# A change to a kernel

A Trainium2 kernel in raw Bass. Each change is traced through the code before it is run; then its result is given, and at the end why.

## The inputs

From the reference program:

~~~python
kernel_name = 'mk_xattn_ffn_d1_seqx_r4_7d5f06'
~~~

The reference program's inputs, by name, type and shape:

~~~text
x: float32 [32, 256, 256]
ctx_1024: float32 [32, 256, 256]
mask_BxS2_bf0: bool [32, 256]
L0_xattn_Wq: float32 [256, 1024]
L0_xattn_Wk: float32 [256, 1024]
L0_xattn_Wv: float32 [256, 1024]
L0_xattn_Wo: float32 [1024, 256]
L0_xattn_bo: float32 [256]
L0_ffn_router_w: float32 [32, 256]
L0_ffn_router_b: float32 [32]
L0_ffn_weights1: float32 [32, 256, 64]
L0_ffn_bias1: float32 [32, 64]
L0_ffn_weights2: float32 [32, 64, 256]
L0_ffn_bias2: float32 [32, 256]
~~~

## The kernel

This version passes the check below. Parts that the changes do not touch are left out, as marked.

~~~python
import numpy as np
import concourse.bass as bass
import concourse.mybir as mybir
F32 = mybir.dt.float32
F32R = mybir.dt.float32r
BF16 = mybir.dt.bfloat16
I32 = mybir.dt.int32
U32 = mybir.dt.uint32
U8 = mybir.dt.uint8
ALU = mybir.AluOpType
ACT = mybir.ActivationFunctionType
AX = mybir.AxisListType
B, N, D, H, DH = 32, 256, 256, 16, 64
INNER = H * DH
E, FH_ = 32, 64
PAIRS = H // 2
STEPS = B * PAIRS
TOK = B * N
PAGE = 128
PAGES = (TOK - (E - 1) + PAGE - 1) // PAGE + (E - 1)
ROW = 260
C_MEAN, C_RSTD, C_ID, C_EXP = 256, 257, 258, 259
GRP = 5
NRT, NFW, NFX, NFO = 24, 3, 4, 8
NFH = 3
NGRP = PAGES // GRP
PRE0 = -(-(E + 1) // GRP)
ROUND = 1.5 * 2.0 ** 23 * PAGE
WARM = 15
PG = 15
FLT_MAX = float(np.finfo(np.float32).max)
EPS = 1e-5
ITEMS = [("v", 1, 0), ("xT", 0, 1), ("v", 2, 0), ("v", 3, 0), None, ("v", 0, 1), None, ("x2T", 0, -1)]
AHEAD = 3
SPLIT_ROWS = B - 2
K_LG = 16
SLOTS = 3
NXR = 3
FIRST, LAST = -13, STEPS + 20
def later(b):
    return 4 if b < SPLIT_ROWS - 1 else 2 if b < SPLIT_ROWS else 0
def items_of(i):
    row, k = i // PAIRS, i % PAIRS
    out = []
    if 0 <= i + AHEAD < STEPS:
        out.append(("qk", (i + AHEAD) // PAIRS, (i + AHEAD) % PAIRS))
    if i == -1:
        out.append(("v", 0, 0))
    elif ITEMS[k] and i != -3:
        kind, idx, ahead = ITEMS[k]
        out.append((kind, row + ahead, idx))
    out += [("lg", b, 0) for b in range(B) if i == PAIRS * b + K_LG + later(b)]
    return [it for it in out if 0 <= it[1] < B]
def attention_ffn_kernel(nc, x, ctx, mask, wq, wk, wv, wo, bo, rwt, rb, w1, w2, b1, out):
# ... lines 55 to 59 left out
    seq = {it: n for n, it in enumerate(order)}
    with ExitStack() as c:
        def sb(name, shape, dt=F32):
            return c.enter_context(nc.sbuf_tensor(name, shape, dt))
        def sem(name):
            return c.enter_context(nc.semaphore(name))
        pages = nc.dram_tensor("pages", [PAGES * PAGE, ROW], F32, kind="Internal").ap()
        pages_g = pages.rearrange("(g p) c -> p g c", p=128)
        with nc.sbuf_tensor("wqkv", [128, 6, 2, INNER], F32R) as WW:
            W = {n: [WW[:, 2 * k + part, :, :] for part in range(2)] for k, n in enumerate("qkv")}
        EW = sb("ew", [128, E, 2 * FH_ + D])
        WO = (sb("woh", [128, PAIRS, D], F32R), sb("wol", [128, PAIRS, D], F32R))
        RWT = sb("rwt", [128, 2, E])
        RB = sb("rb", [128, 2, E])
        BO = sb("bo", [128, 2, D])
# ... lines 75 to 82 left out
        X = sb("x", [128, 2, 2, D])
        CT = sb("ct", [128, 2, 2, N])
        XBO = sb("xbo", [128, 2, 2, D])
        XH = sb("xh", [128, 2, D])
        XT = (sb("xth", [128, 2, 2, N], F32R), sb("xtl", [128, 2, 2, N], F32R))
        CTT = (sb("ctth", [128, 2, 2, N], F32R), sb("cttl", [128, 2, 2, N], F32R))
        QK = sb("qk", [128, SLOTS, 4, N], F32R)
        HD = sb("hd", [128, SLOTS, 2, 3, N], F32R)
        KD = sb("kd", [128, SLOTS, N], F32R)
        V = sb("v", [128, 2, 2, INNER])
        PBT = sb("pbt", [128, 5, 2, 386])
        PB, PT = [PBT[:, n, :, :] for n in (0, 1, 4)], PBT[:, 2:4, :, :]
        OR = sb("or", [128, 2, 516])
        mean = sb("mean", [128, 128])
        OT = (sb("oth", [128, 4, N], F32R), sb("otl", [128, 4, N], F32R))
        MK = sb("mk", [128, 2, N], U8)
        MF = sb("mf", [128, N])
        M = sb("m", [128, 2, 384])
        DG = sb("dg", [128, 2, 128])
# ... lines 102 to 107 left out
        XR = sb("xr", [128, NXR, 2, ROW])
        XX = sb("xx", [128, 2, 2, D])
        XH2, X2T = XX[:, 0, :, :], XX[:, 1, :, :]
        LG = sb("lg", [128, 2, E])
        LS = sb("ls", [128, 2, E])
        X2P = sb("x2p", [128, 3, 2, N], BF16)
        RWP = sb("rwp", [128, 2, 3, E], BF16)
# ... lines 115 to 118 left out
        OH = sb("oh", [128, 2, E], BF16)
        RK = sb("rk", [128, 2, E])
# ... lines 121 to 134 left out
        def parts(a, n, count, at=0):
            return [a[:, at + j * n:at + (j + 1) * n] for j in range(count)]
        RT = parts(v_flat, ROW, 15) + parts(pbt_flat, ROW, NRT - 15)
        FX = parts(xx_flat, D, 4)
        FXT, FHT = parts(x_flat, D, 2), parts(x_flat, 128, NFH, 2 * D)
        FW = parts(ct_flat, 3 * FH_, NFW)
        B1 = xbo_flat[:, 0:E]
        FO = [MF[:, :], OR[:, 0, 0:D], DG[:, :, :].rearrange("p j n -> p (j n)")] + parts(M[:, :, :].rearrange("p j n -> p (j n)"), D, 3) + parts(XH[:, :, :].rearrange("p t d -> p (t d)"), D, 2)
        PIECES = [("q", 0, 128), ("k", 0, 128), ("q", 128, 512), ("k", 128, 512), ("v", 0, 512), ("q", 512, 1024), ("k", 512, 1024),
                  ("v", 512, 1024), ("o", 0, 4), ("o", 4, 8)]
        STG = [v_flat[:, 0:256], v_flat[:, 256:512], v_flat[:, 512:1280], v_flat[:, 1280:2048], pbt_flat[:, 0:1024], xr_flat[:, 0:1024],
               xx_flat[:, :], pbt_flat[:, 1544:2568], v_flat[:, 2048:3072], v_flat[:, 3072:4096]]
        def piece(k, part):
            n, c0, c1 = PIECES[k]
            if n == "o":
                return STG[k].rearrange("p (c n) -> p c n", n=D), WO[part][:, c0:c1, :]
            return STG[k].rearrange("p (c n) -> p c n", c=2), W[n][part][:, :, c0:c1]
        PS = c.enter_context(nc.psum_tensor("ps", [128, 8, 512], F32))
        B_S, B_PT, B_O, B_WO, B_IT = 0, 2, 4, 5, 6
        B_H, B_Y = 2, 4
        SCORES = ((B_S, 0, 0, 0), (B_S, 128, 1, 0), (B_S, N, 0, 1), (B_S + 1, 0, 1, 1))
        RKP = PS[:, B_O, 400:400 + 3 * E]
        l_w = [sem(f"l_w{k}") for k in range(len(PIECES))]
        l_qk = [sem(f"l_qk{j}") for j in range(SLOTS)]
        l_c = [sem(f"l_c{j}") for j in range(5)]
        l_x, l_ct, l_mk = ([sem(f"{n}{j}") for j in range(2)] for n in ("l_x", "l_ct", "l_mk"))
        l_pre = [sem(f"l_pre{k}") for k in range(NGRP - PRE0 + 1)]
        w_lo = [sem(f"w_lo{k}") for k in range(len(PIECES))]
        p_s, p_it, p_pt, p_pv, p_wo, p_rk = (sem(n) for n in ("p_s", "p_it", "p_pt", "p_pv", "p_wo", "p_rk"))
        a_w, a_ex, a_pt, a_oh, a_xt, a_ct, a_qk, a_v, a_x2t = (
            sem(n) for n in ("a_w", "a_ex", "a_pt", "a_oh", "a_xt", "a_ct", "a_qk", "a_v", "a_x2t"))
        (v_c, v_mx, v_rc, v_pn, v_xt, v_st, v_xh, v_dg, v_x2, v_s2, v_xh2, v_lg, v_oh, v_cn, v_pg, v_ad, v_t, v_ql, v_m8, v_mi, v_ex, v_ls) = (
            sem(n) for n in ("v_c", "v_mx", "v_rc", "v_pn", "v_xt", "v_st", "v_xh", "v_dg", "v_x2", "v_s2", "v_xh2",
                             "v_lg", "v_oh", "v_cn", "v_pg", "v_ad", "v_t", "v_ql", "v_m8", "v_mi", "v_ex", "v_ls"))
        g_c, g_rs, g_xb, g_m, g_r2, g_id, g_t, g_kd, g_ct, g_rw, g_p, g_fx, g_oh, g_ol = (
            sem(n) for n in ("g_c", "g_rs", "g_xb", "g_m", "g_r2", "g_id", "g_t", "g_kd", "g_ct", "g_rw", "g_p", "g_fx", "g_oh", "g_ol"))
        g_sc = [[sem(f"g_sc{j}{t}") for t in range(2)] for j in range(NXR)]
        f_rt = [sem(f"f_rt{j}") for j in range(NRT)]
        f_w = [sem(f"f_w{j}") for j in range(3)]
        f_o = [sem(f"f_o{j}") for j in range(NFO)]
        fv_x, fp_t, fa_t, fa_w, fp_h, fa_h, fp_y, fv_o, fv_1 = (
            sem(n) for n in ("fv_x", "fp_t", "fa_t", "fa_w", "fp_h", "fa_h", "fp_y", "fv_o", "fv_1"))
        def flat(a):
            return a.rearrange("p c n -> p (c n)")
        def bank_of(it):
            return B_IT + seq[it] % 2
        def step_of(b, k):
            return PAIRS * b + k + (later(b) if k >= K_LG else 0)
        def row_at(i, k):
            for b in range(B):
                if step_of(b, k) == i:
                    return b
        def first_row_of(g):
            return max(0, -(-(GRP * g - E) // 2))
        def fill_step(g):
            return 2 * g + 4 if g < PRE0 else PAIRS * first_row_of(g) + 8
        SPLITS = {-8: (0, 1), -7: (2,), -6: (3,), -2: (4,), -1: (5, 6), 0: (7,), 2: (8,), 4: (9,)}
        DVE_SPLITS = 5
        K_ST1, K_RS1, K_XH = -12, -9, -8
        K_LOAD, K_CT, K_M, K_DG, K_XB = -16, -8, -6, -1, -3
        K_X2, K_RS2, K_XH2, K_RK, K_PG, K_ADDR = 13, 13, 14, 20, 21, 26
        K_SPLIT = (15, 16, 17, 18, 18)
        block = c.enter_context(nc.Block())
        @block.sync
        def _(sp):
            def load_x(b):
                if b >= 2:
                    sp.wait_ge(v_xh, 2 * (b - 1))
                    sp.wait_ge(g_xb, b - 1)
                sp.dma_start(X[:, b % 2, :, :], x_v[b]).then_inc(l_x[b % 2], 16)
            def load_context(b):
                if b >= 2:
                    sp.wait_ge(g_ct, b - 1)
                sp.dma_start(CT[:, b % 2, :, :], c_v[b]).then_inc(l_ct[b % 2], 16)
            def load_mask(b):
                if b >= 2:
                    sp.wait_ge(g_m, 4 * (b - 1))
                sp.dma_start(MK[:, b % 2, :], mask[b].partition_broadcast(128)).then_inc(l_mk[b % 2], 16)
            def spread(i):
                j = i % SLOTS
                if i == 0:
                    sp.wait_ge(g_kd, 2)
                sp.wait_ge(v_ql, i + 1)
                if i >= SLOTS:
                    sp.wait_ge(p_s, 2 * (i - SLOTS + 1))
                for h in range(2):
                    own, other = slice(64 * h, 64 * h + 64), slice(64 - 64 * h, 128 - 64 * h)
                    sp.dma_start(HD[own, j, h, :, :].bitcast(F32), QK[own, j, 0:3, :].bitcast(F32)).then_inc(l_qk[j], 16)
                    sp.dma_start(HD[other, j, h, 0:2, :].bitcast(F32), QK[own, j, 3:0:-2, :].bitcast(F32)).then_inc(l_qk[j], 16)
                    sp.dma_start(KD[own, j, 128 * h:128 * h + 128].bitcast(F32), QK[own, j, 2, 0:128].bitcast(F32)).then_inc(l_qk[j], 16)
            def weights(k):
                n, c0, c1 = PIECES[k]
                src = {"q": wq, "k": wk, "v": wv, "o": wo}[n].rearrange("(c p) n -> p c n", p=128)
                sp.dma_start(piece(k, 0)[0], src[:, c0:c1, :] if n == "o" else src[:, :, c0:c1]).then_inc(l_w[k], 16)
            load_x(0)
            load_context(0)
# ... lines 231 to 242 left out
            weights(7)
            sp.wait_ge(g_c, 2)
            for i in range(FIRST, LAST):
                if 0 <= i + AHEAD < STEPS:
# ... lines 247 to 283 left out
        def _(pe):
# ... lines 285 to 304 left out
            def transpose_x(it):
                b, bank = it[1], PS[:, bank_of(it), :]
                bank_free(it)
                pe.wait_ge(v_xh, 2 * (b + 1))
                for ch in range(2):
                    for t in range(2):
                        ins = pe.transpose(bank[:, ch * 256 + t * 128:ch * 256 + t * 128 + 128],
                                           XH[:, t, ch * 128:ch * 128 + 128], ident[:, :])
                ins.then_inc(p_it, 1)
# ... lines 314 to 336 left out
            def values_of_context(it):
                _, b, idx = it
                j, t, half, bank = b % 2, idx % 2, idx // 2, PS[:, bank_of(it), :]
                bank_free(it)
                if b == 0 and idx in (0, 2):
                    pe.wait_ge(w_lo[4 if idx == 0 else 7], 1)
                for ch in range(2):
                    (ch_hi, ch_lo), cols = [a[:, j, ch, t * 128:t * 128 + 128] for a in CTT], slice(half * 512, half * 512 + 512)
                    pe.matmul(bank, ch_hi, W["v"][0][:, ch, cols], start=ch == 0, stop=False)
                    pe.matmul(bank, ch_hi, W["v"][1][:, ch, cols], start=False, stop=False)
                    ins = pe.matmul(bank, ch_lo, W["v"][0][:, ch, cols], start=False, stop=ch == 1)
                ins.then_inc(p_it, 1)
            def transpose_x2(it):
                b, bank = it[1], PS[:, bank_of(it), :]
                bank_free(it)
                pe.wait_ge(v_xh2, 2 * (b + 1))
                for ch in range(2):
                    for t in range(2):
                        ins = pe.transpose(bank[:, ch * 256 + t * 128:ch * 256 + t * 128 + 128],
                                           XH2[:, t, ch * 128:ch * 128 + 128], ident[:, :])
                ins.then_inc(p_it, 1)
# ... lines 358 to 380 left out
            def item(it):
                if it[0] == "qk":
                    queries_keys(it)
                elif it[0] == "v":
                    values_of_context(it)
                elif it[0] == "xT":
                    transpose_x(it)
                elif it[0] == "x2T":
                    transpose_x2(it)
                else:
                    route(it)
            def scores(i):
                j = i % SLOTS
                def second(h, dst):
                    pe.matmul(dst, HD[:, j, h, 0, 128:256], HD[:, j, h, 1, :], start=True, stop=False)
                    return pe.matmul(dst, HD[:, j, h, 0, 128:256], HD[:, j, h, 2, :], start=False, stop=True)
# ... lines 397 to 408 left out
            def transposes(i):
                pe.wait_ge(v_pn, 2 * i + 2)
                for h in range(2):
                    if i >= 1:
                        pe.wait_ge(a_pt, 2 * (i - 1) + h + 1)
                    for k in range(3):
                        ins = pe.transpose(PS[:, B_PT + h, k * 128 + k // 2:k * 128 + k // 2 + 128],
                                           PB[i % 3][:, h, k * 128:k * 128 + 128], ident[:, :])
                    ins.then_inc(p_pt, 1)
            def ranks_of(b):
                done = min(step_of(b, K_RK) - 2, STEPS)
                pe.wait_ge(v_oh, 2 * (b + 1))
                pe.wait_ge(a_oh, done)
                pe.matmul(RKP[:, 0:E], tri[:, :], OH[:, 0, :], start=True, stop=True)
                pe.matmul(RKP[:, E:2 * E], tri[:, :], OH[:, 1, :], start=True, stop=False)
                pe.matmul(RKP[:, E:2 * E], ones[:, :], OH[:, 0, :], start=False, stop=True)
                pe.matmul(RKP[:, 2 * E:3 * E], ones[:, :], OH[:, 0, :], start=True, stop=False)
                pe.matmul(RKP[:, 2 * E:3 * E], ones[:, :], OH[:, 1, :], start=False, stop=True).then_inc(p_rk, 1)
            def values(m):
                b, p = divmod(2 * m, PAIRS)
                j = b % 2
                if m >= 1:
                    pe.wait_ge(a_oh, 2 * m)
                pe.wait_ge(v_mx, 4 * min(2 * m + 4, STEPS))
                ranked = row_at(2 * m + 2, K_RK)
                if ranked is not None:
                    pe.wait_ge(v_cn, 2 * (ranked + 1))
                pe.wait_ge(a_pt, 4 * m + 4)
                if m == 0:
                    pe.wait_ge(v_c, 6)
                if p in (0, 4):
                    pe.wait_ge(a_v, 4 * b + (2 if p == 0 else 4))
                def product(step, h, k, bank, at, c0, c1, start, stop):
                    col = (2 * (p + step) + h) * 64
                    return pe.matmul(PS[64 * h:64 * h + 64, bank, at:at + c1 - c0], V[:, j, k, col:col + 64], PT[:, step, h, c0:c1],
                                     start=start, stop=stop)
# ... lines 445 to 450 left out
                for h in range(2):
                    product(1, h, 0, B_O, 257, 128, 257, True, False)
                for h in range(2):
                    ins = product(1, h, 1, B_O, 257, 257, 386, False, True)
                ins.then_inc(p_pv, 1)
            def project(i):
                b, p = divmod(i, PAIRS)
                if b == 0 and p in (0, 4):
                    pe.wait_ge(w_lo[8 + p // 4], 1)
                pe.wait_ge(g_oh, i + 1)
                pe.wait_ge(g_ol, i + 1)
                if p == 0 and b >= 1:
                    pe.wait_ge(v_x2, b)
                for t in range(2):
                    at = 128 * (t if i % 2 == 0 else 1 - t)
                    (oh, ol), (wh, wl) = [a[:, i % 4, at:at + 128] for a in OT], [w[:, p, :] for w in WO]
                    dst = PS[:, B_WO, t * D:t * D + D]
                    pe.matmul(dst, oh, wh, start=p == 0 and t == 0, stop=False, skip_group_check=True)
                    pe.matmul(dst, oh, wl, start=False, stop=False, skip_group_check=True)
                    ins = pe.matmul(dst, ol, wh, start=False, stop=p == PAIRS - 1, skip_group_check=True)
                ins.then_inc(p_wo, 1)
            def keep_warm(n):
                for _ in range(n):
                    pe.matmul(PS[:, B_S, :], XT[0][:, 0, 0, 0:128], XT[0][:, 0, :, :], start=True, stop=True)
            for i in range(FIRST, LAST):
                its = items_of(i)
                if i == STEPS + 3:
                    pe.wait_ge(v_mx, 4 * STEPS)
                    keep_warm(15)
                if i in (0, 1):
                    for it in its:
                        item(it)
                    its = []
                if 0 <= i < STEPS:
                    scores(i)
                if 0 <= i - 2 < STEPS:
                    transposes(i - 2)
                for it in its:
# ... lines 489 to 498 left out
            def f_expert(j):
                pe.wait_ge(f_rt[j % NRT], 16 * (j // NRT + 1))
                experts[j] = pe.value_load(RT[j % NRT][0:1, C_EXP:C_EXP + 1].bitcast(I32), min_val=0, max_val=E - 1)
            def f_transposes(j):
                pe.wait_ge(fv_x, j + 1)
                for ch in range(2):
                    ins = pe.transpose(PS[:, j % 2, ch * 128:ch * 128 + 128], FX[j % NFX][:, ch * 128:ch * 128 + 128], ident[:, :])
                ins.then_inc(fp_t, 1)
            def f_hidden(j):
                pe.wait_ge(fa_t, j + 1)
                pe.wait_ge(fa_w, j + 1)
                for ch in range(2):
                    ins = pe.matmul(PS[:, B_H + j % 2, 0:128], FW[j % NFW][:, ch * FH_:ch * FH_ + 2 * FH_],
                                    FXT[j % 2][:, ch * 128:ch * 128 + 128], start=ch == 0, stop=ch == 1)
                ins.then_inc(fp_h, 1)
            def f_out(j):
                if j == 0:
                    pe.wait_ge(f_w[1], 16)
                pe.wait_ge(fa_h, j + 1)
                if j >= 2:
                    pe.wait_ge(fv_o, j - 1)
                pe.matmul(PS[:, B_Y + j % 2, 0:D], FHT[j % NFH][0:FH_ + 1, :],
                          EW[0:FH_ + 1, bass.ds(experts[j], 1), 2 * FH_:].rearrange("p e n -> p (e n)"), start=True, stop=True).then_inc(fp_y, 1)
# ... lines 522 to 533 left out
        def _(act):
            def split(k):
                act.wait_ge(l_w[k], 16)
                src, hi = piece(k, 0)
                act.copy(hi, src).then_inc(a_w, 1)
# ... lines 539 to 565 left out
            def context_high(b):
                act.wait_ge(l_ct[b % 2], 16 * (b // 2 + 1))
                if b >= 2:
                    act.wait_ge(p_it, max(seq[("qk", b - 2, PAIRS - 1)], seq[("v", b - 2, 3)]) + 1)
                act.copy(flat(CTT[0][:, b % 2, :, :]), flat(CT[:, b % 2, :, :])).then_inc(a_ct, 1)
            def outputs(m):
                act.wait_ge(p_pv, m + 1)
                if m >= 2:
                    act.wait_ge(g_ol, 2 * m - 2)
                act.copy(OR[:, m % 2, 386:514], PS[:, B_S + 1, 256:384]).then_inc(a_oh, 1)
                act.copy(OR[:, m % 2, 0:386], PS[:, B_O, 0:386]).then_inc(a_oh, 1)
            def exponentials(i):
                if i >= 2:
                    act.wait_ge(v_rc, 2 * (i - 1))
                for n, (_bank, _at, h, qb) in enumerate(SCORES):
                    q, buf = 2 * h + qb, PB[i % 3][:, h, qb * 128:128 + 256 * qb]
                    act.wait_ge(v_mx, 4 * i + n + 1)
                    act.activation(buf, buf, ACT.Exp, bias=nm[:, i % 2, q:q + 1], scale=-1.0,
                                   accum_out=sm[:, i % 2, q:q + 1]).then_inc(a_ex, 1)
            def transposed(k):
                if k == 0:
                    act.wait_ge(w_lo[7], 1)
                for h in range(2):
                    act.wait_ge(p_pt, 2 * k + h + 1)
                    if h == 0 and k >= 2:
                        act.wait_ge(p_pv, k // 2)
                    act.copy(PT[:, k % 2, h, 0:385], PS[:, B_PT + h, 0:385]).then_inc(a_pt, 1)
# ... lines 593 to 612 left out
            def f_expert(j):
                act.wait_ge(f_rt[j % NRT], 16 * (j // NRT + 1))
                experts[j] = act.value_load(RT[j % NRT][0:1, C_EXP:C_EXP + 1].bitcast(I32), min_val=0, max_val=E - 1)
            def f_w1(j):
                if j == 0:
                    act.wait_ge(f_w[0], 16)
                if j >= NFW:
                    act.wait_ge(fp_h, j - NFW + 1)
                act.copy(FW[j % NFW][:, 0:2 * FH_], EW[:, bass.ds(experts[j], 1), 0:2 * FH_].rearrange("p e n -> p (e n)")).then_inc(fa_w, 1)
            def f_relu(j):
                if j == 0:
                    act.wait_ge(f_w[2], 16)
                act.wait_ge(fp_h, j + 1)
                if j >= NFH:
                    act.wait_ge(fp_y, j - NFH + 1)
                act.activation(FHT[j % NFH][0:FH_, :], PS[0:FH_, B_H + j % 2, 0:128], ACT.Relu, scale=1.0,
                               bias=B1[0:FH_, bass.ds(experts[j], 1)]).then_inc(fa_h, 1)
            def f_xt(j):
                act.wait_ge(fp_t, j + 1)
                if j >= 2:
                    act.wait_ge(fp_h, j - 1)
                act.copy(FXT[j % 2], PS[:, j % 2, 0:D]).then_inc(fa_t, 1)
            act.wait_ge(p_it, len(order))
            act.wait_ge(fv_1, NFH + NFW)
            for j in range(2):
# ... lines 638 to 645 left out
                    f_expert(j + 2)
                    f_w1(j + 2)
        @block.vector
        def _(dve):
            dve.memset(ones[:, :], 1.0).then_inc(v_c, 1)
            dve.memset(cnt[:, :, :], 0.0).then_inc(v_c, 1)
            dve.memset(incl[:, :, :], 0.0).then_inc(v_c, 1)
            dve.memset(PS[:, B_PT:B_PT + 2, 256:257], 0.0).then_inc(v_c, 1)
            dve.memset(dg4[:, :, :, 1:2], 0.0).then_inc(v_c, 1)
            def split_low(k):
                dve.wait_ge(a_w, k + 1)
                src, hi = piece(k, 0)
                dve.tensor_tensor(piece(k, 1)[1], src, hi.bitcast(F32), ALU.subtract).then_inc(w_lo[k], 1)
            def qk_low(it):
                i = PAIRS * it[1] + it[2]
                dve.wait_ge(a_qk, i + 1)
                dve.tensor_tensor(QK[:, i % SLOTS, 3:1:-1, :], PS[:, bank_of(it), :].rearrange("p (s n) -> p s n", s=2),
                                  QK[:, i % SLOTS, 0:2, :].bitcast(F32), ALU.subtract).then_inc(v_ql, 1)
            def x_low(it):
                b = it[1]
                hi, lo = [flat(t[:, b % 2, :, :]) for t in XT]
                dve.wait_ge(a_xt, b + 1)
                dve.tensor_tensor(lo, PS[:, bank_of(it), :], hi.bitcast(F32), ALU.subtract).then_inc(v_xt, 1)
            def stats1(b, t):
                if t == 0:
                    dve.wait_ge(l_x[b % 2], 16 * (b // 2 + 1))
                    if b >= 1:
                        dve.wait_ge(v_xh, 2 * b)
                dve.bn_stats(st1[:, t, :], X[:, b % 2, t, :]).then_inc(v_st, 1)
            def moments1(b):
                for t in range(2):
                    dve.wait_ge(v_st, 4 * b + t + 1)
                    dve.bn_aggr(mv1[:, t, :], st1[:, t, :]).then_inc(v_st, 1)
            def norm1(b):
                dve.wait_ge(g_rs, 2 * (b + 1))
                dve.wait_ge(v_st, 4 * (b + 1))
                if b >= 1:
                    dve.wait_ge(p_it, seq[("xT", b - 1, 0)] + 1)
                for t in range(2):
                    dve.tensor_scalar(XH[:, t, :], X[:, b % 2, t, :], mv1[:, t, 0:1], rs1[:, t:t + 1],
                                      ALU.subtract, ALU.mult).then_inc(v_xh, 1)
            def degenerate(b):
                j = b % 2
                dve.wait_ge(g_m, 4 * (b + 1))
                if b >= 2:
                    dve.wait_ge(g_fx, 2 * PAIRS * (b - 1))
                dve.tensor_tensor_scan(DG[:, j, :], MF[:, 0:128], MF[:, 0:128], 1.0, ALU.mult, ALU.min).then_inc(v_dg, 1)
                dve.tensor_reduce(dgr[:, :], M[:, j, 0:128], AX.X, ALU.max).then_inc(v_dg, 1)
                dve.wait_ge(v_dg, 3 * b + 2)
                dve.tensor_scalar(dg4[:, j, :, 0], dgr[:, 0:1].to_broadcast([128, 2]),
                                  -FLT_MAX, float(N - 128), ALU.is_equal, ALU.mult).then_inc(v_dg, 1)
            def masked(i):
                b = i // PAIRS
                if i == 0:
                    dve.wait_ge(w_lo[4], 1)
                if i >= 3:
                    dve.wait_ge(p_pt, 2 * (i - 2))
                for n, (bank, at, h, qb) in enumerate(SCORES):
                    q, s, width = 2 * h + qb, slice(qb * 128, 128 + 256 * qb), 128 + 128 * qb
                    if n in (0, 3):
                        dve.wait_ge(p_s, 2 * i + 1 + n // 3)
                    dve.tensor_tensor_reduce(out=PB[i % 3][:, h, s], in0=PS[:, bank, at:at + width], in1=M[:, b % 2, s], scale=-0.125,
                                             scalar=FLT_MAX, op0=ALU.add, op1=ALU.min, accum_out=nm[:, i % 2, q:q + 1]).then_inc(v_mx, 1)
            def normalise(i):
                b, j = i // PAIRS, i % 2
                dve.wait_ge(a_ex, 4 * i + 4)
                if i % PAIRS == 0:
                    dve.wait_ge(v_dg, 3 * (b + 1))
                dve.tensor_tensor(sd[:, j, :], sm[:, j, :], dg4[:, b % 2, :, :].rearrange("p h q -> p (h q)"), ALU.add).then_inc(v_rc, 1)
                dve.wait_ge(v_rc, 2 * i + 1)
                if i >= 2:
                    dve.wait_ge(v_pn, 2 * (i - 1))
                dve.reciprocal(rc[:, j, :], sd[:, j, :]).then_inc(v_rc, 1)
                dve.wait_ge(v_rc, 2 * i + 2)
                recs = rc[:, j, :].rearrange("p (h q) -> p h q", q=2)
                for qb in range(2):
                    buf = PB[i % 3][:, :, qb * 128:128 + 256 * qb]
                    dve.tensor_tensor(buf, buf, recs[:, :, qb:qb + 1].to_broadcast([128, 2, 128 + 128 * qb]), ALU.mult).then_inc(v_pn, 1)
            def residual(b):
                j = b % NXR
                dve.wait_ge(p_wo, PAIRS * (b + 1))
                dve.wait_ge(g_xb, b + 1)
                if b >= NXR:
                    dve.wait_ge(g_sc[j][0], 16 * (b // NXR))
                    dve.wait_ge(g_sc[j][1], 16 * (b // NXR))
                if b == 0:
                    dve.wait_ge(w_lo[5], 1)
                dve.tensor_tensor(XR[:, j, :, 0:D], PS[:, B_WO, :].rearrange("p (t d) -> p t d", t=2), XBO[:, b % 2, :, :],
                                  ALU.add).then_inc(v_x2, 1)
            def stats2(b):
                dve.wait_ge(v_x2, b + 1)
                for t in range(2):
                    dve.bn_stats(st2[:, t, :], XR[:, b % NXR, t, 0:D]).then_inc(v_s2, 1)
            def moments2(b):
                for t in range(2):
                    dve.wait_ge(v_s2, 4 * b + t + 1)
                    dve.bn_aggr(XR[:, b % NXR, t, C_MEAN:C_RSTD + 1], st2[:, t, :]).then_inc(v_s2, 1)
            def norm2(b):
                j = b % NXR
                dve.wait_ge(g_r2, 2 * (b + 1))
                dve.wait_ge(v_s2, 4 * (b + 1))
                if b == 0:
                    dve.wait_ge(w_lo[6], 1)
                else:
                    dve.wait_ge(p_it, seq[("x2T", b - 1, 0)] + 1)
                for t in range(2):
                    dve.tensor_scalar(XH2[:, t, :], XR[:, j, t, 0:D], XR[:, j, t, C_MEAN:C_MEAN + 1], XR[:, j, t, C_RSTD:C_RSTD + 1],
                                      ALU.subtract, ALU.mult).then_inc(v_xh2, 1)
            def logits(b):
                it = ("lg", b, 0)
                dve.wait_ge(p_it, seq[it] + 1)
                if b == 0:
                    dve.wait_ge(l_c[3], 16)
                    dve.wait_ge(l_c[4], 16)
                if b < SPLIT_ROWS:
                    dve.tensor_reduce(LS[:, :, :], PS[:, bank_of(it), 0:6 * E].rearrange("p (t c e) -> p t e c", t=2, c=3), AX.X,
                                      ALU.add).then_inc(v_ls, 1)
                    dve.wait_ge(v_ls, b + 1)
                    dve.tensor_tensor(LG[:, :, :], LS[:, :, :], RB[:, :, :], ALU.add).then_inc(v_lg, 1)
                else:
                    dve.tensor_tensor(LG[:, :, :], PS[:, bank_of(it), 0:2 * E].rearrange("p (t e) -> p t e", t=2), RB[:, :, :],
                                      ALU.add).then_inc(v_lg, 1)
            def greatest(b):
                dve.wait_ge(v_lg, b + 1)
                for t in range(2):
                    dve.max(mx8[:, t, :], LG[:, t, :]).then_inc(v_m8, 1)
            def expert(b):
                dve.wait_ge(v_m8, 2 * (b + 1))
                for t in range(2):
                    dve.max_index(ix8[:, t, :], mx8[:, t, :], LG[:, t, :]).then_inc(v_mi, 1)
            def expert_out(b):
                dve.wait_ge(v_mi, 2 * (b + 1))
                if b >= 1:
                    dve.wait_ge(v_oh, 2 * b)
                dve.tensor_copy(ixf[:, :], ix8[:, :, 0]).then_inc(v_ex, 1)
                dve.tensor_copy(XR[:, b % NXR, :, C_EXP].bitcast(I32), ix8[:, :, 0]).then_inc(v_ex, 1)
            def one_hot(b):
                dve.wait_ge(v_ex, 2 * (b + 1))
                if b >= 1:
                    dve.wait_ge(v_ad, b)
                    dve.wait_ge(p_rk, b)
                for t in range(2):
                    dve.tensor_scalar(OH[:, t, :], iota[:, :], ixf[:, t:t + 1], None, ALU.is_equal).then_inc(v_oh, 1)
            def ranks(b):
                dve.wait_ge(p_rk, b + 1)
                if b >= 1:
                    dve.wait_ge(v_pg, PG * b)
                old, new = cnt[:, b % 2, :], cnt[:, (b + 1) % 2, :]
                dve.tensor_tensor(RK[:, :, :], RKP[:, 0:2 * E].rearrange("p (t e) -> p t e", t=2),
                                  old.unsqueeze(1).to_broadcast([128, 2, E]), ALU.add).then_inc(v_cn, 1)
                dve.tensor_tensor(new, RKP[:, 2 * E:3 * E], old, ALU.add).then_inc(v_cn, 1)
            def two(a):
                return a[:, :].unsqueeze(1).to_broadcast([128, 2, E])
            def new_rows(b):
                dve.wait_ge(v_cn, 2 * b + 2)
                dve.scalar_tensor_tensor(pg_d[:, :], cnt[:, (b + 1) % 2, :], (PAGE - 1) / 2, lim[:, :], ALU.add, ALU.subtract).then_inc(v_pg, 1)
                dve.tensor_tensor(pg_g[:, :, :], RK[:, :, :], two(lim), ALU.is_ge).then_inc(v_pg, 1)
                dve.tensor_tensor(pg_a0[:, :, :], RK[:, :, :], two(off), ALU.add).then_inc(v_pg, 1)
            def new_pages(b):
                dve.wait_ge(v_pg, PG * b + 1)
                dve.tensor_scalar(need_t[:, :], pg_d[:, :], ROUND, ROUND, ALU.add, ALU.subtract).then_inc(v_pg, 1)
            def hand_out(b):
                dve.wait_ge(v_pg, PG * b + 4)
                dve.tensor_tensor_scan(incl[:, b % 2, :], onesf[:, :], need_t[:, :], incl[:, (b + 1) % 2, E - 1:E], ALU.mult, ALU.add).then_inc(v_pg, 1)
                dve.tensor_tensor(pg_nl[:, :], need_t[:, :], lo[:, :], ALU.add).then_inc(v_pg, 1)
            def shift(b):
                dve.wait_ge(v_pg, PG * b + 6)
                dve.tensor_tensor(pg_D[:, :], incl[:, b % 2, :], pg_nl[:, :], ALU.subtract).then_inc(v_pg, 1)
            def moved(b):
                dve.wait_ge(v_pg, PG * b + 7)
                dve.tensor_tensor(pg_gd[:, :, :], pg_g[:, :, :], two(pg_D), ALU.mult).then_inc(v_pg, 1)
            def place(b):
                dve.wait_ge(v_pg, PG * b + 8)
                dve.tensor_tensor(pg_a[:, :, :], pg_a0[:, :, :], pg_gd[:, :, :], ALU.add).then_inc(v_pg, 1)
            def select(b):
                dve.wait_ge(v_pg, PG * b + 9)
                for t in range(2):
                    dve.tensor_tensor_reduce(out=pg_s[:, t, :], in0=OH[:, t, :], in1=pg_a[:, t, :], scale=1.0, scalar=0.0,
                                             op0=ALU.mult, op1=ALU.add, accum_out=adr[:, t:t + 1]).then_inc(v_pg, 1)
            def addresses(b):
                dve.wait_ge(v_pg, PG * b + 11)
                if b >= 2:
                    dve.wait_ge(g_sc[(b - 2) % NXR][0], 16 * ((b - 2) // NXR + 1))
                    dve.wait_ge(g_sc[(b - 2) % NXR][1], 16 * ((b - 2) // NXR + 1))
                dve.tensor_copy(adri[:, b % 2, :], adr[:, :]).then_inc(v_ad, 1)
                dve.scalar_tensor_tensor(pg_nD[:, :], need_t[:, :], 0.0, pg_D[:, :], ALU.is_gt, ALU.mult).then_inc(v_pg, 1)
                dve.tensor_tensor(lim[:, :], lim[:, :], need_t[:, :], ALU.add).then_inc(v_pg, 1)
            def update(b):
                dve.wait_ge(v_pg, PG * b + 12)
                dve.tensor_tensor(off[:, :], off[:, :], pg_nD[:, :], ALU.add).then_inc(v_pg, 1)
                dve.tensor_tensor(lo[:, :], pg_nl[:, :], pg_nD[:, :], ALU.add).then_inc(v_pg, 1)
            dve.wait_ge(g_c, 13)
            dve.wait_ge(v_c, 5)
            for i in range(FIRST, LAST):
                its = items_of(i)
                for k in SPLITS.get(i, ()):
                    if k < DVE_SPLITS:
                        split_low(k)
                if i == 0:
                    qk_low(its[0])
                    its = []
                if i == 1:
                    dve.wait_ge(w_lo[7], 1)
                    dve.memset(PT[:, :, :, 385:386], 1.0 / N).then_inc(v_c, 1)
                if (b := row_at(i, K_PG)) is not None:
                    ranks(b)
                if 0 <= i < STEPS:
                    masked(i)
                if 0 <= i - 1 < STEPS:
                    normalise(i - 1)
                if (b := row_at(i, K_ST1 + 2)) is not None:
                    moments1(b)
                if (b := row_at(i, K_XH)) is not None:
                    norm1(b)
                if (b := row_at(i, K_DG)) is not None:
                    degenerate(b)
                if (b := row_at(i, K_X2)) is not None:
                    residual(b)
                    stats2(b)
                    moments2(b)
                if (b := row_at(i, K_XH2)) is not None:
                    norm2(b)
# ... lines 868 to 904 left out
            def f_norm(j):
                dve.wait_ge(f_rt[j % NRT], 16 * (j // NRT + 1))
                if j >= NFX:
                    dve.wait_ge(fp_t, j - NFX + 1)
                r = RT[j % NRT]
                dve.tensor_scalar(FX[j % NFX], r[:, 0:D], r[:, C_MEAN:C_MEAN + 1], r[:, C_RSTD:C_RSTD + 1],
                                  ALU.subtract, ALU.mult).then_inc(fv_x, 1)
            def f_final(j):
                dve.wait_ge(fp_y, j + 1)
                if j >= NFO:
                    dve.wait_ge(f_o[j % NFO], 16 * (j // NFO))
                dve.scalar_tensor_tensor(FO[j % NFO], PS[:, B_Y + j % 2, 0:D], 0.0, RT[j % NRT][:, 0:D],
                                         ALU.max, ALU.add).then_inc(fv_o, 1)
# ... lines 918 to 928 left out
        def _(gp):
# ... lines 930 to 947 left out
            def split_low(k):
                gp.wait_ge(a_w, k + 1)
                src, hi = piece(k, 0)
                gp.tensor_tensor(piece(k, 1)[1], src, hi.bitcast(F32), ALU.subtract).then_inc(w_lo[k], 1)
            def rstd1(b):
                gp.wait_ge(v_st, 4 * (b + 1))
                if b >= 1:
                    gp.wait_ge(v_xh, 2 * b)
                gp.tensor_scalar(ve1[:, :], mv1[:, :, 1], EPS, None, ALU.add).then_inc(g_t, 1)
                gp.wait_ge(g_t, b + 1)
                gp.tensor_tensor(rs1[:, :], ve1[:, :], mhalf[:, :], ALU.pow).then_inc(g_rs, 2)
                gp.wait_ge(g_rs, 2 * (b + 1))
            def context_low(b):
                hi, lo = [flat(t[:, b % 2, :, :]) for t in CTT]
                gp.wait_ge(a_ct, b + 1)
                gp.tensor_tensor(lo, flat(CT[:, b % 2, :, :]), hi.bitcast(F32), ALU.subtract).then_inc(g_ct, 1)
            def split_router():
                gp.wait_ge(l_c[2], 16)
                gp.tensor_copy(RWP[:, :, 0, :], RWT[:, :, :]).then_inc(g_rw, 1)
                gp.wait_ge(g_rw, 1)
                gp.tensor_tensor(rw_rest[:, :, :], RWT[:, :, :], RWP[:, :, 0, :], ALU.subtract).then_inc(g_rw, 1)
                gp.wait_ge(g_rw, 2)
                gp.tensor_copy(RWP[:, :, 1, :], rw_rest[:, :, :]).then_inc(g_rw, 1)
                gp.wait_ge(g_rw, 3)
                gp.tensor_tensor(rw_rest[:, :, :], rw_rest[:, :, :], RWP[:, :, 1, :], ALU.subtract).then_inc(g_rw, 1)
                gp.wait_ge(g_rw, 4)
                gp.tensor_copy(RWP[:, :, 2, :], rw_rest[:, :, :]).then_inc(g_rw, 1)
                gp.wait_ge(g_rw, 5)
            def split_x2(b, n):
                if n == 0:
                    gp.wait_ge(a_x2t, b + 1)
                    if b >= 1:
                        gp.wait_ge(p_it, seq[("lg", b - 1, 0)] + 1)
                else:
                    gp.wait_ge(g_p, 5 * b + n)
                x2, part = flat(X2T[:, :, :]), flat(X2P[:, n // 2, :, :])
                if n % 2:
                    gp.tensor_tensor(x2, x2, part, ALU.subtract).then_inc(g_p, 1)
                else:
                    gp.tensor_copy(part, x2).then_inc(g_p, 1)
            def x_bias(b):
                if b == 0:
                    gp.wait_ge(l_c[0], 16)
                    gp.wait_ge(l_c[1], 16)
                gp.wait_ge(l_x[b % 2], 16 * (b // 2 + 1))
                if b >= 2:
                    gp.wait_ge(v_x2, b - 1)
                gp.tensor_tensor(XBO[:, b % 2, :, :], X[:, b % 2, :, :], BO[:, :, :], ALU.add).then_inc(g_xb, 1)
# ... lines 996 to 1012 left out
            def rstd2(b):
                j = b % NXR
                gp.wait_ge(v_s2, 4 * (b + 1))
                gp.tensor_scalar(ve2[:, :], XR[:, j, :, C_RSTD], EPS, None, ALU.add).then_inc(g_r2, 1)
                gp.wait_ge(g_r2, 2 * b + 1)
                gp.tensor_tensor(XR[:, j, :, C_RSTD], ve2[:, :], mhalf[:, :], ALU.pow).then_inc(g_r2, 1)
                gp.iota(XR[:, j, :, C_ID].bitcast(I32), [[128, 2]], base=N * b, channel_multiplier=1).then_inc(g_id, 1)
            def dispatch(b):
                gp.wait_ge(v_ad, b + 1)
                gp.wait_ge(g_id, b + 1)
                if b == 0:
                    gp.wait_ge(l_pre[0], 16 * PRE0)
                for g in range(PRE0, NGRP):
                    if first_row_of(g) == b:
                        gp.wait_ge(l_pre[g - PRE0 + 1], 16)
                for t in range(2):
                    gp.indirect_dma_start(pages[:, :], bass.IndirectOffsetOnAxis(adri[:, b % 2, t:t + 1], 0), XR[:, b % NXR, t, :], None,
                                          bounds_check=PAGES * PAGE - 1, oob_is_err=False).then_inc(g_sc[b % NXR][t], 16)
            def out_split(k):
                raw, j = OR[:, k // 2 % 2, :], k // PAIRS % 2
                if k % 2:
                    first, means = raw[:, 386:514], raw[:, 385:386]
                    queries = raw[:, 257:515].rearrange("p (t n) -> p t n", n=129)[:, :, 0:128]
                else:
                    first, means = raw[:, 0:128], raw[:, 256:257]
                    queries = raw[:, 0:256].rearrange("p (t n) -> p t n", n=128)
                high, low = [o[:, k % 4, :].rearrange("p (t n) -> p t n", n=128) for o in OT]
                gp.wait_ge(a_oh, 2 * (k // 2) + 2)
                gp.tensor_tensor(mean[:, :], DG[:, j, :], means.to_broadcast([128, 128]), ALU.mult).then_inc(g_fx, 1)
                gp.wait_ge(g_fx, 2 * k + 1)
                gp.tensor_tensor(first, first, mean[:, :], ALU.add).then_inc(g_fx, 1)
                gp.wait_ge(g_fx, 2 * k + 2)
                if k >= 4:
                    gp.wait_ge(p_wo, k - 3)
                gp.tensor_copy(high, queries).then_inc(g_oh, 1)
                gp.wait_ge(g_oh, k + 1)
                gp.tensor_tensor(low, queries, high.bitcast(F32), ALU.subtract).then_inc(g_ol, 1)
            for i in range(FIRST, LAST):
                if 0 <= i - 4 < STEPS:
                    out_split(i - 4)
                if i == PAIRS:
                    split_router()
                if i == K_M:
                    gp.memset(HD[:, :, :, 2, :].bitcast(F32), 0.0).then_inc(g_kd, 1)
                    gp.memset(KD[:, :, :].bitcast(F32), 0.0).then_inc(g_kd, 1)
                for k in SPLITS.get(i, ()):
                    if k >= DVE_SPLITS:
                        split_low(k)
                if (b := row_at(i, K_RS1)) is not None:
                    rstd1(b)
                if (b := row_at(i, K_CT)) is not None:
                    context_low(b)
                if (b := row_at(i, K_M)) is not None:
                    mask_tile(b)
# ... lines 1067 to 1080 left out
_OUTS = [((B, N, D), "float32")]
def kernel(x, ctx_1024, mask_BxS2_bf0, L0_xattn_Wq, L0_xattn_Wk, L0_xattn_Wv, L0_xattn_Wo, L0_xattn_bo, L0_ffn_router_w,
# ... lines 1083 to 1094 left out
    for name, a in given.items():
        a = _np.ascontiguousarray(a)
        arrays[f"in_{name}_dram"] = a
        args.append(nc.dram_tensor(f"in_{name}_dram", a.shape, _mybir.dt.from_np(a.dtype), kind="ExternalInput").ap())
    for i, (shape, dtype) in enumerate(_OUTS):
        args.append(nc.dram_tensor(f"out_{i}_dram", shape, _mybir.dt.from_np(_np.dtype(dtype)), kind="ExternalOutput").ap())
# ... lines 1101 to 1104 left out
~~~

## The check

Each version is built for the chip and then run in the instruction-level simulator with its race detector on. The run must end, and the outputs must be finite and agree with the reference within bounds. A version can fail by a data race, a semaphore race, a deadlock, NaN or inf, wrong values, a read of memory that it has not written, or a refusal by the build. The simulator fills memory that was never written with NaN and refuses most reads of bytes that still belong to an earlier tile. The race detector takes semaphore waits and drains, with what follows from them, as order. Queue order serves between TensorE's matmuls and transposes, except in the row-tile case below; on another engine it does not order a compute instruction's write after an earlier compute instruction's read, whatever the distance. It also counts as data races, when nothing orders them, two engines on one PSUM bank and 32-partition quadrant, reads included; two matmuls from different row tiles of one tiling mode into one bank and quadrant; and two Pool instructions in which different Q7 cores both read or both write the same 16 partitions, the cores being counted from each operand's start partition. A wait on an engine's compute instruction covers its earlier compute instructions. Most reads of SBUF or PSUM bytes last written under another tensor's name are refused, padding included.

## Change 1, to the kernel above

~~~diff
--- before.py
+++ after.py
@@ -38,7 +38,7 @@
 NXR = 3
 FIRST, LAST = -13, STEPS + 20
 def later(b):
-    return 4 if b < SPLIT_ROWS - 1 else 2 if b < SPLIT_ROWS else 0
+    return 4 if b < SPLIT_ROWS else 2 if b < B - 1 else 0
 def items_of(i):
     row, k = i // PAIRS, i % PAIRS
     out = []
@@ -163,11 +163,11 @@
         p_s, p_it, p_pt, p_pv, p_wo, p_rk = (sem(n) for n in ("p_s", "p_it", "p_pt", "p_pv", "p_wo", "p_rk"))
         a_w, a_ex, a_pt, a_oh, a_xt, a_ct, a_qk, a_v, a_x2t = (
             sem(n) for n in ("a_w", "a_ex", "a_pt", "a_oh", "a_xt", "a_ct", "a_qk", "a_v", "a_x2t"))
-        (v_c, v_mx, v_rc, v_pn, v_xt, v_st, v_xh, v_dg, v_x2, v_s2, v_xh2, v_lg, v_oh, v_cn, v_pg, v_ad, v_t, v_ql, v_m8, v_mi, v_ex, v_ls) = (
+        (v_c, v_mx, v_rc, v_pn, v_xt, v_st, v_xh, v_dg, v_x2, v_s2, v_xh2, v_lg, v_oh, v_cn, v_pg, v_ad, v_t, v_ql, v_m8, v_mi, v_ex, v_ls, v_hd, v_of, v_oth, v_otl) = (
             sem(n) for n in ("v_c", "v_mx", "v_rc", "v_pn", "v_xt", "v_st", "v_xh", "v_dg", "v_x2", "v_s2", "v_xh2",
-                             "v_lg", "v_oh", "v_cn", "v_pg", "v_ad", "v_t", "v_ql", "v_m8", "v_mi", "v_ex", "v_ls"))
-        g_c, g_rs, g_xb, g_m, g_r2, g_id, g_t, g_kd, g_ct, g_rw, g_p, g_fx, g_oh, g_ol = (
-            sem(n) for n in ("g_c", "g_rs", "g_xb", "g_m", "g_r2", "g_id", "g_t", "g_kd", "g_ct", "g_rw", "g_p", "g_fx", "g_oh", "g_ol"))
+                             "v_lg", "v_oh", "v_cn", "v_pg", "v_ad", "v_t", "v_ql", "v_m8", "v_mi", "v_ex", "v_ls", "v_hd", "v_of", "v_oth", "v_otl"))
+        g_c, g_rs, g_xb, g_m, g_r2, g_id, g_t, g_ct, g_rw, g_p, g_fx, g_oh, g_ol = (
+            sem(n) for n in ("g_c", "g_rs", "g_xb", "g_m", "g_r2", "g_id", "g_t", "g_ct", "g_rw", "g_p", "g_fx", "g_oh", "g_ol"))
         g_sc = [[sem(f"g_sc{j}{t}") for t in range(2)] for j in range(NXR)]
         f_rt = [sem(f"f_rt{j}") for j in range(NRT)]
         f_w = [sem(f"f_w{j}") for j in range(3)]
@@ -191,7 +191,7 @@
         SPLITS = {-8: (0, 1), -7: (2,), -6: (3,), -2: (4,), -1: (5, 6), 0: (7,), 2: (8,), 4: (9,)}
         DVE_SPLITS = 5
         K_ST1, K_RS1, K_XH = -12, -9, -8
-        K_LOAD, K_CT, K_M, K_DG, K_XB = -16, -8, -6, -1, -3
+        K_LOAD, K_CT, K_M, K_DG, K_XB = -16, -8, -6, 0, -3
         K_X2, K_RS2, K_XH2, K_RK, K_PG, K_ADDR = 13, 13, 14, 20, 21, 26
         K_SPLIT = (15, 16, 17, 18, 18)
         block = c.enter_context(nc.Block())
@@ -213,7 +213,7 @@
             def spread(i):
                 j = i % SLOTS
                 if i == 0:
-                    sp.wait_ge(g_kd, 2)
+                    sp.wait_ge(v_hd, 2)
                 sp.wait_ge(v_ql, i + 1)
                 if i >= SLOTS:
                     sp.wait_ge(p_s, 2 * (i - SLOTS + 1))
@@ -457,8 +457,12 @@
                 b, p = divmod(i, PAIRS)
                 if b == 0 and p in (0, 4):
                     pe.wait_ge(w_lo[8 + p // 4], 1)
-                pe.wait_ge(g_oh, i + 1)
-                pe.wait_ge(g_ol, i + 1)
+                if i < STEPS - 1:
+                    pe.wait_ge(g_oh, i + 1)
+                    pe.wait_ge(g_ol, i + 1)
+                else:
+                    pe.wait_ge(v_oth, 1)
+                    pe.wait_ge(v_otl, 1)
                 if p == 0 and b >= 1:
                     pe.wait_ge(v_x2, b)
                 for t in range(2):
@@ -476,7 +480,7 @@
                 its = items_of(i)
                 if i == STEPS + 3:
                     pe.wait_ge(v_mx, 4 * STEPS)
-                    keep_warm(15)
+                    keep_warm(5)
                 if i in (0, 1):
                     for it in its:
                         item(it)
@@ -652,6 +656,8 @@
             dve.memset(incl[:, :, :], 0.0).then_inc(v_c, 1)
             dve.memset(PS[:, B_PT:B_PT + 2, 256:257], 0.0).then_inc(v_c, 1)
             dve.memset(dg4[:, :, :, 1:2], 0.0).then_inc(v_c, 1)
+            dve.memset(HD[:, :, :, 2, :].bitcast(F32), 0.0).then_inc(v_hd, 1)
+            dve.memset(KD[:, :, :].bitcast(F32), 0.0).then_inc(v_hd, 1)
             def split_low(k):
                 dve.wait_ge(a_w, k + 1)
                 src, hi = piece(k, 0)
@@ -721,6 +727,22 @@
                 for qb in range(2):
                     buf = PB[i % 3][:, :, qb * 128:128 + 256 * qb]
                     dve.tensor_tensor(buf, buf, recs[:, :, qb:qb + 1].to_broadcast([128, 2, 128 + 128 * qb]), ALU.mult).then_inc(v_pn, 1)
+            def last_out_split():
+                k = STEPS - 1
+                raw, j = OR[:, k // 2 % 2, :], k // PAIRS % 2
+                first, means = raw[:, 386:514], raw[:, 385:386]
+                queries = raw[:, 257:515].rearrange("p (t n) -> p t n", n=129)[:, :, 0:128]
+                high, low = [o[:, k % 4, :].rearrange("p (t n) -> p t n", n=128) for o in OT]
+                dve.wait_ge(a_oh, STEPS)
+                dve.wait_ge(p_it, seq[("xT", B - 1, 0)] + 1)
+                dve.tensor_tensor(XH[:, 0, 0:128], DG[:, j, :], means.to_broadcast([128, 128]), ALU.mult).then_inc(v_of, 1)
+                dve.wait_ge(v_of, 1)
+                dve.tensor_tensor(first, first, XH[:, 0, 0:128], ALU.add).then_inc(v_of, 1)
+                dve.wait_ge(v_of, 2)
+                dve.wait_ge(p_wo, k - 3)
+                dve.tensor_copy(high, queries).then_inc(v_oth, 1)
+                dve.wait_ge(v_oth, 1)
+                dve.tensor_tensor(low, queries, high.bitcast(F32), ALU.subtract).then_inc(v_otl, 1)
             def residual(b):
                 j = b % NXR
                 dve.wait_ge(p_wo, PAIRS * (b + 1))
@@ -838,6 +860,8 @@
             dve.wait_ge(v_c, 5)
             for i in range(FIRST, LAST):
                 its = items_of(i)
+                if i == K_XH:
+                    norm1(0)
                 for k in SPLITS.get(i, ()):
                     if k < DVE_SPLITS:
                         split_low(k)
@@ -853,9 +877,11 @@
                     masked(i)
                 if 0 <= i - 1 < STEPS:
                     normalise(i - 1)
+                if i == STEPS + 2:
+                    last_out_split()
                 if (b := row_at(i, K_ST1 + 2)) is not None:
                     moments1(b)
-                if (b := row_at(i, K_XH)) is not None:
+                if (b := row_at(i, K_XH)) is not None and b >= 1:
                     norm1(b)
                 if (b := row_at(i, K_DG)) is not None:
                     degenerate(b)
@@ -1048,13 +1074,10 @@
                 gp.wait_ge(g_oh, k + 1)
                 gp.tensor_tensor(low, queries, high.bitcast(F32), ALU.subtract).then_inc(g_ol, 1)
             for i in range(FIRST, LAST):
-                if 0 <= i - 4 < STEPS:
+                if 0 <= i - 4 < STEPS - 1:
                     out_split(i - 4)
                 if i == PAIRS:
                     split_router()
-                if i == K_M:
-                    gp.memset(HD[:, :, :, 2, :].bitcast(F32), 0.0).then_inc(g_kd, 1)
-                    gp.memset(KD[:, :, :].bitcast(F32), 0.0).then_inc(g_kd, 1)
                 for k in SPLITS.get(i, ()):
                     if k >= DVE_SPLITS:
                         split_low(k)
~~~

### Trace

1. Diff, in order:
 - `later(b)`: row 29 goes 2→4, row 30 goes 0→2, row 31 stays 0.
 - Semaphores: `v_hd, v_of, v_oth, v_otl` come in, `g_kd` goes.
 - `K_DG`: -1→0.
 - `spread(0)` waits `v_hd` 2 instead of `g_kd` 2.
 - `project(255)` waits `v_oth`/`v_otl` 1 instead of `g_oh`/`g_ol` 256.
 - `keep_warm(15)` becomes 5 (bank 0).
 - HD and KD memsets move from Pool to DVE.
 - New `last_out_split` on DVE at i=258 (OR, DG, XH, OT); Pool stops at k=254.
 - `norm1(0)` runs before the splits of i=-8.

2. Steps of the tail under the new `later`. Logit items: row 28 at 244, row 29 at 232+16+4=252, row 30 at 240+16+2=258, row 31 at 264. `ranks_of`: 248, 256, 262, 268. DVE `ranks`: 249, 257, 263, 269. `K_ADDR`: 254, 262, 268, 274, all below LAST=276. Does `ranks(b)`, which waits `v_pg` PG*b, come before `update(b-1)` on the same queue? The gap between rows is now 6 for both 29→30 and 30→31. Before, the gaps 28→29 and 29→30 were also 249→255→261, so the same offsets inside DVE's iteration served there. No inversion arises.

3. Can `logits(30)` overwrite LG while `max_index` of row 29 reads it? `ranks_of(29)` at PE step 256 waits `v_oh` 60, which follows one_hot, `v_ex` and `v_mi`. The item lg(30) at 258 comes after it on PE, and `logits` waits its `p_it`. For row 31 it is 262 before 264. Ordered.

4. RKP lies in bank 4 beside the values. `ranks_of(29)` at 256: `done`=min(254,256)=254, so m=126 has been copied out. For m=127, 2m+2=256 gives `ranked`=29, so `values(127)` waits `v_cn` 60, issued by DVE `ranks(29)` at 257. For m=126, `row_at(254, K_RK)` is now None, and no rank group is pending there. `ranks_of(30)` at 262 waits `a_oh` 256. No bank conflict.

5. X2T is single. x2T items: row 29 at 247, 30 at 255, 31 at 263; each falls after the previous row's lg (244, 252, 258). Row 29's `split_x2` steps at Pool are 247, 248, 249, 250, 250, the offsets that row 28 has. The waits in `evacuate` and `route` are left out; the relative order matches inner rows.

6. HD/KD memsets. Shapes are 3·2·256=1536 and 768 fp32 elements, legal for DVE in SBUF. Writers after them: `spread`'s DMAs, which wait `v_hd` 2 before i=0; later spreads are on the same issuing queue behind that wait. PE reads follow `l_qk`. Neither HD nor KD is among the STG slices, so no staging data is hit. The removed `g_kd` wait also gave SP cover over early Pool work; but `load_x`, `load_context` and `load_mask` carry their own `g_xb`, `g_ct`, `g_m` waits. No printed line still names `g_kd`.

7. Semaphore total: 10+3+5+6+13+10+6+9+22+14+6+24+3+8+9=148 before, 151 after. The Trainium skill's overview gives 256 per core. Some of those are reserved; there is likely room.

8. `degenerate(b)` now at DVE 8b, after masked(8b) and normalise(8b-1). Its consumer `normalise(8b)` runs at 8b+1 and waits `v_dg` 3(b+1). For b=0: degenerate at 0, normalise(0) at 1. For b=31: 248, 249. Its wait `g_fx` 16(b-1) is at most 480, reached by Pool k=239, while Pool now ends at 510. Does Pool's next `mask_tile`, 8b+2, form a cycle by waiting on degenerate(b)? DVE's step 8b needs `g_m` 4(b+1) from Pool step 8b-6 and PE steps up to 8b, whose projects need earlier Pool steps. No cycle. Pool's DG read follows `a_oh`, which descends from normalise and hence from `v_dg`.

9. `norm1(0)` at -8: `moments1(0)` is at -10 on DVE and `rstd1(0)` at -9 on Pool, neither needing the splits of -8. The later call is excluded by `b >= 1`, so `v_xh` still counts two per row. The old order let a `v_xh` wait cover `split_low(0)` and (1). Who used that? V's overwrite of the staging bytes needs the reads done; the PE chain has x_low's `v_xt`, issued after those splits, and the w_lo waits. `queries_keys` is left out, but `x_low(0)` at or after -7 sits behind both splits, so its completion covers them as well.

10. `last_out_split`, k=255, m=127: OR slot 1, DG slot 31%2=1, OT slot 3.
 - OR: `a_oh` 256 means both copies of m=127 are in. Pool's k=254 uses OR[1] columns 0..256; DVE uses 257..384, 385 and 386..513. Disjoint.
 - XH scratch: last written by norm1(31), read by PE transpose xT(31). The wait `p_it` seq+1 orders the read, and the write through PE's `v_xh` wait.
 - In-place add waits `v_of` 1; the copy waits `v_of` 2; the subtraction waits `v_oth` 1.
 - OT slot 3: last reader is project(251); `p_wo` k-3=252 closes it, and Pool's write of k=251 precedes that project.
 - DG: degenerate(31) was waited on by normalise(248).
 - Operands all start at partition 0 in SBUF, so the held/hang rule for different quadrants does not apply.

11. Deadlock at 258? DVE waits for outputs(127): `values(127)` needs `v_cn` 60 (DVE 257), `a_pt` 512 from transposes(255) at PE 257, needing `v_pn` 512 from DVE 256. `p_wo` 252 needs Pool k=251 at Pool 255. PE's lg(30) at 258 needs row 30's x2T evacuation and an older bank. None needs DVE past 258. Then project(255) takes `v_otl` 1, `p_wo` 256 frees `residual(31)` at DVE 261. The exact call lines of `values` and `project` are left out; `ranks_of`'s relation to 2m+2 fixes `values` after 256.

12. FO reuse in the expert phase: DG, OR[0], XH. Pool's last reads (k=254) reach DVE through `g_ol` 255, project, `p_wo` 256, residual(31). DVE's own reads of DG and XH are covered by `v_of` 2. A left-out tail wait on `g_ol` 256 would hang, but nothing printed has one.

13. `keep_warm(5)`: bank 0 only, after `v_mx` 1024; outputs read bank 1 columns 256..383 and bank 4. Fewer repetitions change no value.

14. Weighing: no fault found. The riskiest access is the XH scratch write and OT slot 3 write by DVE, closed by `dve.wait_ge(p_it, seq[("xT", B - 1, 0)] + 1)` and `dve.wait_ge(p_wo, k - 3)`. Remaining risk lies in left-out waits on the shortened Pool counters. The forecast is a pass.

Verdict before the run: it passes the check (chance of passing: 86 in 100).

### Result

The version failed with a data race.

~~~text
RaceCondition: Single-core race (core 0)
READ(m) without proper synchronization with prior op WRITE(m) which is Pool instruction #24, but this READ is only synchronized with Pool instructions through #21.
Prior Instruction I-35663 :  PL TensorScalarAffineSelect out=[dt.float32@m_set:[[768, 128], [1, 128]]] in=[R[Pool_val_-8388609_35664], dt.float32@m_set+128:[[768, 128], [1, 128]]] base=0 pattern=[[-1, 128]] channel_multiplier=1 compare_op=AluOpType.is_ge fill_value=nan  update:S[g_m]++1
Current Instruction I-27908 : DVE TENSOR_TENSOR_REDUCE_ADD_MIN wait:S[p_s]>=1 out=[dt.float32@pbt_set:[[3860, 128], [1, 128]], dt.float32@nm_set:[[8, 128], [1, 1]]] in=[dt.float32@ps_set:[[4096, 128], [1, 128]], dt.float32@m_set:[[768, 128], [1, 128]], 340282346638528860000000000000000000000, -0.125] isa_opcode=174 verify=True op_name=TENSOR_TENSOR_REDUCE_ADD_MIN rd1_en=True subdim=0 shape=CustomDveShape.TTSS imm2=0.0 row=1 perf_max=0 stateful=False 
~~~

## Trying a fix

The message names Pool instruction #24, the affine select that writes `M` and increments `g_m`, and a DVE reduce that reads `M` into `PB` while DVE is ordered only after Pool #21. That reader is `masked(0)`: it waits `w_lo[4]` and `p_s`, never `g_m`. Its cover was `degenerate(b)`, which waits `g_m` 4(b+1) and stood at DVE step 8b-1, ahead of `masked(8b)` on the queue. `K_DG = 0` puts it at 8b, where the loop calls `masked(i)` first, so every row's first read loses the cover. Step 8 checked only `normalise` as consumer. The repair can place the `g_m` wait before the first read of `M` in each row. Putting it in `masked` keeps the later `degenerate` and mends all rows; restoring -1 would undo the move.

~~~diff
--- before.py
+++ after.py
@@ -705,4 +705,6 @@
                 if i == 0:
                     dve.wait_ge(w_lo[4], 1)
+                if i % PAIRS == 0:
+                    dve.wait_ge(g_m, 4 * (b + 1))
                 if i >= 3:
                     dve.wait_ge(p_pt, 2 * (i - 2))
~~~

With the wait at i = 8b, all four `g_m` increments of row b precede every read of its half of `M`. The tile is due at Pool step 8b-6, and the same count was awaited at 8b-1 before the change, so no cycle is expected. Later `g_m` increments follow the counted ones on Pool. The remaining risk is a hidden fault in the moved `norm1(0)`, the last output split or the left-out waits of `mask_tile`; a pass is more likely. Chance of passing: 85 in 100.

The patched version passed the check.

The run confirms that the race is gone; the patched version was not run on a chip. The patch cures the fault and keeps `K_DG = 0`. That four `g_m` increments cover all of a row's writes to `M` is taken from the printed counts and the pass, since the body of `mask_tile` is left out. "every row's first read loses the cover" is false: from b = 2, `residual(b - 2)` at DVE step 8b-3 already reaches Pool step 8b-5, after `mask_tile(b)`. There the wait repeats order. "Step 8 checked only" `normalise` is false too: it also checked Pool's `DG` read.

## Why change 1 failed

The rule is the check's: a read on one engine needs a path of semaphore waits or drains from the other engine's earlier write. Before the change, row 0 had that path because DVE's queue met `dve.wait_ge(g_m, 4 * (b + 1))` in `degenerate(b)` before `masked`. On a chip nothing would hold DVE back either: the Trainium skill's architecture page calls unsynchronised access to one memory a real hazard. Whether stale mask bytes would actually be read depends on timing, not run.

The trace in hindsight. The forecast was wrong at step 8. It moved `degenerate` to 8b, then checked who uses its results, `v_dg` and `DG`, and whether its waits could form a cycle. It even wrote that DVE's step 8b needs `g_m` 4(b+1), treating the step as one unit. It never asked who else on DVE had been relying on that wait.

Listing the readers of `M` would have shown it: `masked` takes `in1=M[:, b % 2, s]`, and its own waits were on `w_lo[4]`, `p_pt` and `p_s`. From row 2 on, a path comes through `residual(b - 2)`; rows 0 and 1 have no such earlier row. The message shows the fault in row 0 only, and whether row 1 has another path rests on lines left out.

Step 9 did ask the right kind of question, about cover lost or gained when `norm1(0)` moved. The same question was not put to `K_DG`. Step 14 found no fault for that reason, and it wrongly placed the remaining risk in left-out waits on the shortened Pool counters. The count of 148 to 151 semaphores in step 7 recounts correctly.

To carry over. When a block holding a wait moves later in an engine's loop, list the instructions on that engine that it no longer precedes. Check that each access that the wait had ordered (here the first reads of `M`) still has a path of semaphore waits or drains, either by a wait of its own, by an earlier one on its queue, or through another engine.
